# A change to a kernel

A Trainium2 kernel in raw Bass. Each change is traced through the code before it is run; then its result is given, and at the end why.

## The inputs

From the reference program:

~~~python
kernel_name = 'mk_recurrent_d1_jaxref_r8_0f5f28'
~~~

The reference program's inputs, by name, type and shape:

~~~text
L0_attn_hidden_states: float32 [2, 1024, 512]
L0_attn_Wqkv: float32 [1536, 512]
L0_attn_q_ln_w: float32 [512]
L0_attn_q_ln_b: float32 [512]
L0_attn_k_ln_w: float32 [512]
L0_attn_k_ln_b: float32 [512]
L0_attn_Wout: float32 [512, 512]
L0_ffn_gate_w: int32 [512, 1792]
L0_ffn_gate_z: int32 [4, 1792]
L0_ffn_gate_s: float32 [4, 1792]
L0_ffn_up_w: int32 [512, 1792]
L0_ffn_up_z: int32 [4, 1792]
L0_ffn_up_s: float32 [4, 1792]
L0_ffn_down_w: int32 [1792, 512]
L0_ffn_down_z: int32 [14, 512]
L0_ffn_down_s: float32 [14, 512]
~~~

## The kernel

This version passes the check below. Parts that the changes do not touch are left out, as marked.

~~~python
from contextlib import ExitStack
import concourse.bass as bass
from concourse import mybir
F32 = mybir.dt.float32
F32R = mybir.dt.float32r
BF16 = mybir.dt.bfloat16
I32 = mybir.dt.int32
ALU = mybir.AluOpType
ACT = mybir.ActivationFunctionType
AX = mybir.AxisListType
P = 128
BATCH, SEQ, D = 2, 1024, 512
HEADS, HD = 32, 16
INNER = 1792
TOK = BATCH * SEQ
TILES = TOK // P
KT = D // P
IT = INNER // P
GH = 4
GROUPS = HEADS // GH
NG = BATCH * GROUPS
QT = SEQ // P
VW = HD + 1
JOBS = 12
HALF = INNER // 2
NHALF = 2 * JOBS
CLIP = 8.0
EPS = 1e-5
# ... lines 29 to 34 stand in the diff
    x_t = x.rearrange("b (t p) d -> (b t) p d", p=P)
    out_t = out.rearrange("b (t p) d -> (b t) p d", p=P)
    with ExitStack() as ctx:
        def sem(name):
            return ctx.enter_context(nc.semaphore(name))
        def sb_in(c):
            return lambda name, shape, dt: c.enter_context(nc.sbuf_tensor(name, shape, dt))
        sb = sb_in(ctx)
        bank = [ctx.enter_context(nc.psum_tensor(f"bank{n}", [P, 512], F32)) for n in range(4)]
        pair = [ctx.enter_context(nc.psum_tensor(f"pair{n}", [P, 2, 512], F32)) for n in range(2)]
        wo_hi = sb("wo_hi", [P, KT, D], F32R)
        wo_lo = sb("wo_lo", [P, KT, D], F32R)
        ident = sb("ident", [P, P], F32)
# ... lines 48 to 53 stand in the diff
        mx1 = sb("mx1", [P, 2, GH, 4], F32)
        s_sb = sb("s_sb", [P, 4, 512], F32)
        xin_c = sb("xin_c", [P, 4, D], F32)
        oin_v = sb("oin_v", [P, QT * GH * VW], F32)
# ... lines 58 to 60 left out
        qs, ks = [as_slot(s_sb, b=2)], [as_slot(xin_c, b=1)[:, 0]]
        vs = [oin_v[:, :].rearrange("p (t w) -> p t w", t=QT)]
        oin = oin_v[:, 0:D]
        with ExitStack() as ca:
            sa = sb_in(ca)
            raw_qkv = sa("raw_qkv", [P, KT, 3 * D], F32)
            raw_out = sa("raw_out", [P, KT, D], F32)
            wq_hi = sa("wq_hi", [P, KT, 3 * D], F32R)
            wq_lo = sa("wq_lo", [P, KT, 3 * D], F32R)
            lnb = sa("lnb", [P, 4, D], F32)
            xin = sa("xin", [P, 2, D], F32)
            xn = sa("xn", [P, D], F32)
            xt_hi = sa("xt_hi", [P, 2, KT, P], F32R)
            xt_lo = sa("xt_lo", [P, 2, KT, P], F32R)
            qk = sa("qk", [P, 2, D], F32)
# ... lines 76 to 81 stand in the diff
            mvq = sa("mvq", [P, 2, 2], F32)
# ... lines 83 to 89 stand in the diff
            qs.append(sbb("qs1", [P, 2, GH, 512], BF16))
            ks.append(sbb("ks1", [P, GH, SEQ], BF16))
# ... lines 92 to 95 left out
            zst = sbb("zst", [P, HALF], F32)
            sst = sbb("sst", [P, HALF], F32)
# ... lines 98 to 101 left out
            rec = sbb("rec", [P, 2, 4, GH], F32)
        with ExitStack() as cc:
# ... lines 104 to 115 stand in the diff
        stk_in = [[sem(f"stk_in{n}_{b}") for b in range(2)] for n in range(2)]
        LOADS = (16 * 15, 16 * 14)
        def load(sp, i, s, b):
            cols = slice(b * 512, (b + 1) * 512)
            p0 = (i % 2) * 64
            for r, both in enumerate(((0, 0), (1, 0), (2, 0), (0, 1), (1, 1), (0, 2))):
                rows = slice(r * HD, (r + 1) * HD)
                src = stk[:, bass.ds(i // GROUPS, 1), bass.ds(p0, 64), bass.ds((i % GROUPS) // 2, 1), :, :]
# ... lines 124 to 147 left out
        PLACES = 3 * NSTEP
# ... lines 149 to 178 left out
        def at(x, last):
# ... lines 180 to 184 left out
        def take(dve, pc, b, n):
            qt, j, k0, w = pc
            src = b[:, 0:w]
            dst = mx0[:, j, qt:qt + 1] if qt < 4 else mx1[:, k0 // 512, j, qt - 4:qt - 3]
# ... lines 189 to 195 left out
        def score(pe, s, pc, b, n):
            qt, j, k0, w = pc
            if not (isinstance(n, int) and n < 3):
# ... lines 199 to 201 left out
        def over_halves(dve, n):
            dve.wait_ge(m_free, n)
# ... lines 204 to 209 stand in the diff
        x_stat, x_mv, x_var, x_rstd, xn_done = sem("x_stat"), sem("x_mv"), sem("x_var"), sem("x_rstd"), sem("xn_done")
        xt_ps, xhi_done, xlo_done = sem("xt_ps"), sem("xhi_done"), sem("xlo_done")
        proj_v, proj_q, proj_k = sem("proj_v"), sem("proj_q"), sem("proj_k")
        v_copy, v_clip, v_out = sem("v_copy"), sem("v_clip"), [sem(f"v_out{u}") for u in range(2)]
        qk_clip, qk_stat, qk_mv, qk_mid = sem("qk_clip"), sem("qk_stat"), sem("qk_mv"), sem("qk_mid")
        qk_var, qk_rstd, qk_ln = sem("qk_var"), sem("qk_rstd"), sem("qk_ln")
        qk_ps, part_h, part_r, part_m, part_l, part_out = (
            sem("qk_ps"), sem("part_h"), sem("part_r"), sem("part_m"), sem("part_l"), [sem(f"part_out{n}") for n in range(2)])
# ... lines 218 to 221 left out
        b_t = [pair[0][:, n, :] for n in range(2)]
# ... lines 223 to 232 left out
        with nc.Block() as block:
            @block.sync
            def _(sp):
                sp.dma_start(xin[:, 0, :], x_t[0]).then_inc(x_in[0], 16)
                for kt in range(KT):
                    sp.dma_start(raw_qkv[:, kt, :], wproj[kt, :, 0:3 * D]).then_inc(raw_in[kt], 16)
                    if kt == 0:
                        sp.dma_start(ident[:, :], ident_in).then_inc(cst_in, 16)
                        sp.dma_start(identb[:, :], identb_in).then_inc(cst_in, 16)
# ... lines 242 to 247 stand in the diff
                            sp.wait_ge(v_out[n], 8 * QT)
                            sp.wait_ge(part_out[n], 8 * QT)
# ... lines 250 to 285 left out
                def low(t, u, s):
                    for a in range(2):
                        pool.wait_ge(part_m, 2 * t + a + 1)
                        pool.tensor_tensor(parts[s][:, a, :, 2, u * P:(u + 1) * P],
                                           res[:, a, :].rearrange("p (k s) -> p k s", k=KT),
                                           parts[s][:, a, :, 1, u * P:(u + 1) * P], ALU.subtract).then_inc(part_l, 1)
# ... lines 292 to 317 left out
            def _(act):
# ... lines 319 to 345 left out
                def store_parts(c, s, need):
                    act.wait_ge(part_l, need)
                    for a in range(2):
                        dst = stk[a, bass.ds(c // 4, 1), :, :, :, bass.ds((c % 4) * 2 * P, 2 * P)]
                        act.dma_start(dst.rearrange("a p k w s -> (a p) (k w) s"),
                                     parts[s][:, a, :, :, :].rearrange("p k w s -> p (k w) s")).then_inc(part_out[s], 16)
                for kt in range(KT):
                    act.wait_ge(raw_in[kt], 16)
                    for cols in W_COLS:
                        act.activation(wq_hi[:, kt, cols], raw_qkv[:, kt, cols], ACT.Copy).then_inc(whi_done, 1)
                    if kt == 1:
                        x_hi(0, 0)
                def body(c, s, q, first, last):
                    for u in range(2):
                        t = 2 * c + u
# ... lines 361 to 366 stand in the diff
                            reused = u == 1 and not (isinstance(q, int) and q == 0)
                            split(t - 1, 1 - u, s if u == 1 else 1 - s, 16 * 2 * q if reused else None)
                        for kt in wo_parts(t):
                            act.wait_ge(wo_in, 16)
                            act.activation(wo_hi[:, kt, :], raw_out[:, kt, :], ACT.Copy).then_inc(wo_hi_done, 1)
# ... lines 372 to 496 left out
            def _(pe):
                def x_trans(t):
# ... lines 499 to 501 left out
                    for kt in range(KT):
                        mm = pe.transpose(b_xt[:, kt * P:(kt + 1) * P], xn[:, kt * P:(kt + 1) * P], ident[:, :])
                    mm.then_inc(xt_ps, 1)
                def project(t, u, n, b, done, free):
# ... lines 506 to 508 left out
                    cols = slice(n * D, (n + 1) * D)
                    for kt in range(KT):
                        if isinstance(t, int) and t < 1:
                            pe.wait_ge(wlo_done, 2 * kt + (1 if n == 2 else 2))
                        for i, (l, r) in enumerate(((xt_lo, wq_hi), (xt_hi, wq_lo), (xt_hi, wq_hi))):
                            mm = pe.matmul(b[:, :], l[:, u, kt, :], r[:, kt, cols],
                                           start=(kt == 0 and i == 0), stop=(kt == KT - 1 and i == 2))
                    mm.then_inc(done, 1)
                def qk_trans(t):
                    for a in range(2):
# ... lines 519 to 524 stand in the diff
                pe.wait_ge(cst_in, 32)
                x_trans(0)
                def body(c, s, q, first, last):
                    for u in range(2):
                        t = 2 * c + u
# ... lines 530 to 535 stand in the diff
                        project(t, u, 1, b_k, proj_k, (qk_clip, 2 * t))
                tile_pairs(pe, body)
                for n, pc in enumerate(EARLY):
# ... lines 539 to 547 left out
        xc_in, xuse_d, xuse_p = [sem(f"xc_in{n}") for n in range(4)], sem("xuse_d"), sem("xuse_p")
        def load_x(sp, b, u):
            sp.dma_start(xin_c[:, u, :], x_t[4 * b + u]).then_inc(xc_in[u], 16)
        mask_in = sem("mask_in")
        s_full = [sem(f"s_full{n}") for n in range(2)]
# ... lines 553 to 559 stand in the diff
        PV0 = 3
# ... lines 561 to 564 left out
        def groups(eng, body):
            with eng.Fori(0, NG // 2 - 1) as ip:
                for s in range(2):
                    body(2 * ip + s, s, ip, None)
            for s in range(2):
                body(NG - 2 + s, s, NG // 2 - 1, s == 1)
# ... lines 571 to 592 stand in the diff
                            load_x(sp, 0, u)
# ... lines 594 to 602 left out
            def _(pool):
                pool.sem_inc(ot_done, EXTRA)
                pool.sem_inc(pv_done, PV0)
                def chain(mx, n):
                    apart(pool, "pool")
                    pool.tensor_scalar(dneg[:, :], mx.rearrange("p j t -> p (j t)"), -1.0, None, ALU.mult).then_inc(d_chain, 1)
# ... lines 609 to 612 left out
                    pool.tensor_tensor(dres[:, :], dneg[:, :], d3[:, 0, :], ALU.subtract).then_inc(d_chain, 1)
                    pool.wait_ge(d_chain, 5 * n + 3)
                    apart(pool, "pool")
# ... lines 616 to 642 stand in the diff
                def send_d(s, b, done):
                    act.dma_start(qs[s][ROWS_MAX:ROWS, b, :, :].rearrange("a j (t c) -> a (j t) c", c=P), dt_sb[b][:, :])\
                       .then_inc(done, 16)
                def send_d1(s, count, n):
                    act.wait_ge(s_full[0], count)
                    act.activation(dt_sb[1][:, :], pair[0][0:48, 0, 0:P // 2].bitcast(BF16), ACT.Copy).then_inc(d_copied, 1)
                    act.wait_ge(d_copied, n)
                    send_d(s, 1, d1_in)
                def exps(i, e, p, last):
# ... lines 652 to 654 left out
                    act.activation(pr[e % 3][:, 2 * p:2 * p + 2, 0:w], pair[p][:, :, 0:w], ACT.Exp, scale=SCALE)\
                       .then_inc(exp_done, 1)
# ... lines 657 to 672 stand in the diff
                        if e == D1_AT + 1 and not last:
# ... lines 674 to 678 left out
                    if D1_AT == NSTEP - 1 and not last:
# ... lines 680 to 686 stand in the diff
                def normalise(i, k, last):
                    work, qb = ("O1", "O0")[k], 1 - k
                    dve.wait_ge(m_full, base(i) + at(work, last) + 1)
                    src = ring_bank(work, last)[:, :].rearrange("p (t j w) -> p t j w", t=4, j=GH)
                    dve.reciprocal(rec[:, k, :, :], src[:, :, :, HD]).then_inc(rec_done, 1)
                    dve.wait_ge(rec_done, 2 * i + k + 1)
                    dst = o_sb[:, bass.ds(i, 1), 4 * qb:4 * qb + 4, :].rearrange("p a t (j d) -> p (a t) j d", j=GH)
                    dve.tensor_tensor(dst, src[:, :, :, 0:HD], rec[:, k, :, :].unsqueeze(3).to_broadcast([P, 4, GH, HD]),
# ... lines 695 to 720 left out
            def _(pe):
# ... lines 722 to 753 left out
                def pv(i, s, e):
# ... lines 755 to 758 left out
                    for j in range(GH):
                        mm = pe.matmul(b_o[32 * j:32 * j + VW, c0:512], vs[s][:, kt, j * VW:(j + 1) * VW],
# ... lines 761 to 763 left out
                def trans_o(i, k, to):
                    pe.wait_ge(ot_done, EXTRA + 2 * i + k + 1)
                    for t in range(4):
                        mm = pe.transpose(to[:, t * P:(t + 1) * P], ot[:, t * P:(t + 1) * P], ident[:, :])
# ... lines 768 to 773 left out
                def body(i, s, ip, last):
                    for e in range(NSTEP):
# ... lines 776 to 781 left out
                        for h in range(3 * e, 3 * e + 3):
# ... lines 783 to 788 left out
                            for half in (0, 1):
                                if not last and (EARLY[LATER_KEYS], EARLY[0])[half] in plan[h]:
                                    pe.wait_ge(stk_in[1 - s][half], LOADS[half] * (ip + 1 + s))
# ... lines 792 to 794 left out
                        if e == D1_AT and not last:
                            pe.wait_ge(exp_done, 2 * NSTEP * i + 2 * e + 1)
                            trans_d(2 * i + 2, pair[0][:, 0, :], s_full[0])
# ... lines 798 to 818 stand in the diff
            body(NB - 1, True)
        with nc.Block() as block:
            @block.sync
            def _(sp):
# ... lines 823 to 825 left out
                def body(b, last):
# ... lines 827 to 833 left out
                    for u in range(4):
                        if last:
                            sp.wait_ge(*((y_add, u // 2 + 1) if u % 2 else (xuse_p, C_P + 4 * b + u // 2 + 1)))
                        else:
                            sp.wait_ge(xuse_p, C_P + 4 * b + u + 1)
                        sp.dma_start(out_t[4 * b + u], s_sb[:, u, :]).then_inc(o_stored[u], 16)
                blocks(sp, body)
                for n in range(4):
                    sp.wait_ge(o_stored[n], C_ST + 4 * TILES)
# ... lines 843 to 879 stand in the diff
                blocks(pool, body)
            @block.scalar
            def _(act):
                def copy(dst, src):
                    return act.activation(dst, src, ACT.Copy)
                def load_o(b, u):
                    act.wait_ge(o_tr, 4 * b + u + 1)
                    t = 4 * b + u
                    src = o_sb[:, bass.ds((t // QT) * GROUPS, GROUPS), bass.ds(t % QT, 1), :]
# ... lines 889 to 895 stand in the diff
                def copy_s(b, u):
# ... lines 897 to 955 stand in the diff
            def _(dve):
# ... lines 957 to 970 stand in the diff
                    dve.tensor_tensor(xc_lo[:, :, cols], pair[u // 2][:, u % 2, :].rearrange("p (k c) -> p k c", k=KT),
                                      xc_hi[:, :, cols].bitcast(F32), ALU.subtract).then_inc(xc_l, 1)
                for u in range(4):
# ... lines 974 to 991 stand in the diff
                    for u in range(4):
# ... lines 993 to 1075 stand in the diff
    def bits(a):
        return (np.ascontiguousarray(a, np.float32).view(np.uint32) >> 16).astype(np.uint16)
# ... lines 1078 to 1088 left out
    low = bf(slope - h - mid)
# ... lines 1090 to 1135 left out
~~~

## The check

Each version is built for the chip and then run in the instruction-level simulator with its race detector on. The run must end, and the outputs must be finite and agree with the reference within bounds. A version can fail by a data race, a semaphore race, a deadlock, NaN or inf, wrong values, a read of memory that it has not written, or a refusal by the build. The simulator fills memory that was never written with NaN and refuses most reads of bytes that still belong to an earlier tile. The race detector takes semaphore waits and drains, with what follows from them, as order. Queue order serves between TensorE's matmuls and transposes, except in the row-tile case below; on another engine it does not order a compute instruction's write after an earlier compute instruction's read, whatever the distance. It also counts as data races, when nothing orders them, two engines on one PSUM bank and 32-partition quadrant, reads included; two matmuls from different row tiles of one tiling mode into one bank and quadrant; and two Pool instructions in which different Q7 cores both read or both write the same 16 partitions, the cores being counted from each operand's start partition. A wait on an engine's compute instruction covers its earlier compute instructions. Most reads of SBUF or PSUM bytes last written under another tensor's name are refused, padding included.

## Change 1, to the kernel above

~~~diff
--- before.py
+++ after.py
@@ -29,6 +29,7 @@
 SCALE = HD ** -0.5
 ROWS_MAX = 108
 ROWS = 111
+SGU = 2 * KT * IT
 def build(nc, x, wproj, lnw, w_all, z_all, s_all, ident_in, identb_in, tri_in, behind_in, qrows, krows, out):
     stk = nc.dram_tensor("stk", [2, BATCH, P, KT, 3, SEQ], BF16).ap()
     vscr = nc.dram_tensor("vscr", [BATCH, QT, P, GROUPS, GH * VW], F32).ap()
@@ -48,6 +49,7 @@
         identb = sb("identb", [P, P], BF16)
         xmean = sb("xmean", [P, TILES], F32)
         xrstd = sb("xrstd", [P, TILES], F32)
+        sgu = sb("sgu", [P, SGU], F32)
         sg0 = sb("sg0", [P, 512], F32)
         tri = sg0
         mx0 = sb("mx0", [P, GH, 4], F32)
@@ -76,6 +78,7 @@
             res = sa("res", [P, 2, D], F32)
             parts = [sa(f"parts{n}", [P, 2, KT, 3, 2 * P], BF16) for n in range(2)]
             vst = sa("vst", [P, 2, HEADS, VW], F32)
+            sraw = sa("sraw", [P, P], F32)
             st6x = sa("st6x", [P, 6], F32)
             st6q = sa("st6q", [P, 2, 6], F32)
             mvx = sa("mvx", [P, 2, 2], F32)
@@ -83,7 +86,8 @@
             vex = sa("vex", [P, 3], F32)
             rsq = sa("rsq", [P, 2], F32)
             mhalf = sa("mhalf", [P, 1], F32)
-        w_f = sb("w_f", [P, JOBS * INNER], F32)
+        w_gu = sb("w_gu", [P, 2 * KT * INNER], F32R)
+        w_d = sb("w_d", [P, KT * INNER], F32)
         o_sb = sb("o_sb", [P, NG, QT, GH * HD], F32)
         with ExitStack() as cb:
             sbb = sb_in(cb)
@@ -104,12 +108,17 @@
             sc = sb_in(cc)
             xc_hi = sc("xc_hi", [P, KT, 512], F32R)
             xc_lo = sc("xc_lo", [P, KT, 512], F32R)
-            ws_hi = [sc(f"ws_hi{n}", [P, 3, 512], F32R) for n in range(2)]
-            ws_lo = [sc(f"ws_lo{n}", [P, 3, 512], F32R) for n in range(2)]
-            h_hi = [sc(f"h_hi{n}", [P, 512], F32R) for n in range(2)]
-            h_lo = [sc(f"h_lo{n}", [P, 512], F32R) for n in range(2)]
-            sg = [sg0, sc("sg1", [P, 512], F32)]
-            xnc = sc("xnc", [P, 2, D], F32)
+            wd_hi = [sc(f"wd_hi{n}", [P, 512], F32R) for n in range(2)]
+            wd_lo = [sc(f"wd_lo{n}", [P, 512], F32R) for n in range(2)]
+            acc = [[sc("gate0", [P, 512], F32), sc("gate1", [P, 512], F32)], [sc("up0", [P, 512], F32), sg0]]
+            h_hi = [sc(f"h_hi{n}", [P, 512], F32R) for n in range(3)]
+            h_lo = [sc(f"h_lo{n}", [P, 512], F32R) for n in range(3)]
+            xnc = [sc(f"xnc{n}", [P, D], F32) for n in range(2)]
+            with ExitStack() as c1:
+                sg = [sb_in(c1)(f"sg{n}", [P, 512], F32) for n in (1, 2)]
+                xnc += [sb_in(c1)(f"xnc{n}", [P, D], F32) for n in (2, 3)]
+            with ExitStack() as c2:
+                of_hi, of_lo = zip(*[[sb_in(c2)(f"{name}{n}", [P, 512], F32R) for name in ("of_hi", "of_lo")] for n in (1, 0)][::-1])
         passed = {kind: sem(f"passed_{kind}") for kind in ("pool", "dve", "pe", "sp")}
         def apart(eng, kind):
             eng.sem_inc(passed[kind], 1)
@@ -204,6 +213,7 @@
             dve.tensor_tensor(mx1[:, 0, :, :], mx1[:, 0, :, :], mx1[:, 1, :, :], ALU.max).then_inc(mx1_done, 1)
         raw_in, x_in = [sem(f"raw_in{kt}") for kt in range(KT)], [sem(f"x_in{u}") for u in range(2)]
         cst_in, lnw_in, wo_in = sem("cst_in"), sem("lnw_in"), sem("wo_in")
+        sraw_in, sgu_ps, sgu_done = sem("sraw_in"), sem("sgu_ps"), sem("sgu_done")
         wo_hi_done, wo_lo_done = sem("wo_hi_done"), sem("wo_lo_done")
         setup_done = sem("setup_done")
         whi_done, wlo_done = sem("whi_done"), sem("wlo_done")
@@ -242,6 +252,7 @@
                         sp.dma_start(xin[:, 1, :], x_t[1]).then_inc(x_in[1], 16)
                 sp.dma_start(lnb[:, :, :], lnw.rearrange("(a n) d -> a n d", a=1).to_broadcast([P, 4, D]))\
                   .then_inc(lnw_in, 16)
+                sp.dma_start(sraw[0:SGU, :], s_all[0:2 * KT * 2, :].rearrange("h (i p) -> (h i) p", p=P)).then_inc(sraw_in, 16)
                 def body(c, s, q, first, last):
                     if last:
                         for n in range(2):
@@ -361,6 +372,9 @@
                         copy_v(t, u, c)
                         if not (last and u == 1):
                             x_hi(t + 1, 1 - u)
+                        if first and u == 0:
+                            act.wait_ge(sgu_ps, 1)
+                            act.activation(sgu[:, :], b_t[1][:, 0:SGU], ACT.Copy).then_inc(sgu_done, 1)
                         if u == 1 and not first:
                             store_parts(c - 1, 1 - s, 4 * c)
                         if not (first and u == 0):
@@ -519,6 +533,8 @@
                         pe.wait_ge(qk_ln, 2 * t + a + 1)
                         if not (isinstance(t, int) and t < 1):
                             pe.wait_ge(part_r, 2 * t - 1 + a)
+                        elif a == 1:
+                            pe.wait_ge(sgu_done, 1)
                         for kt in range(KT):
                             mm = pe.transpose(b_t[a][:, kt * P:(kt + 1) * P], qk[:, a, kt * P:(kt + 1) * P], ident[:, :])
                         mm.then_inc(qk_ps, 1)
@@ -530,6 +546,9 @@
                         project(t, u, 2, b_v, proj_v, (v_copy, t))
                         if not (last and u == 1):
                             x_trans(t + 1)
+                        if first and u == 0:
+                            pe.wait_ge(sraw_in, 16)
+                            pe.transpose(b_t[1][:, 0:SGU], sraw[0:SGU, :], ident[0:SGU, 0:SGU]).then_inc(sgu_ps, 1)
                         project(t, u, 0, b_q, proj_q, (qk_clip, 2 * t - 1))
                         if not (first and u == 0):
                             qk_trans(t - 1)
@@ -553,7 +572,12 @@
         exp_done, pv_done = sem("exp_done"), sem("pv_done")
         d_chain, d_copied, d0_in, d1_in = sem("d_chain"), sem("d_copied"), sem("d0_in"), sem("d1_in")
         ot_done, rec_done, o_clear = sem("ot_done"), sem("rec_done"), sem("o_clear")
-        z_in, z_conv, z_sub, z_mul = sem("z_in"), sem("z_conv"), sem("z_sub"), sem("z_mul")
+        z_in, z_conv, z_sub, w_ready = sem("z_in"), sem("z_conv"), sem("z_sub"), sem("w_ready")
+        Z_IN = (32, 64, 112)
+        def half_of(ip, n):
+            return (2 * ip, 2 * ip + 1, 2 * NHALF // 3 + ip)[n]
+        def w_half(ip, n):
+            return w_d[:, bass.ds(ip * HALF, HALF)] if n == 2 else sst[:, :]
         USES = (NSTEP + 1, NSTEP)
         D1_USE = D1_AT + 1
         EXTRA = 1
@@ -571,22 +595,24 @@
         with nc.Block() as block:
             @block.sync
             def _(sp):
-                def half_job(jj):
-                    if not (isinstance(jj, int) and jj == 0):
-                        sp.wait_ge(z_mul, jj)
+                def half_job(ip, n):
+                    jj = half_of(ip, n)
+                    if not (isinstance(ip, int) and 3 * ip + n == 0):
+                        sp.wait_ge(w_ready, 3 * ip + n)
                     sp.dma_start(zst[:, :].bitcast(I32), z_all[bass.ds(jj, 1), :].to_broadcast([P, HALF])).then_inc(z_in, 16)
-                    sp.dma_start(sst[:, :], s_all[bass.ds(jj, 1), :].to_broadcast([P, HALF])).then_inc(z_in, 16)
-                    sp.dma_start(w_f[:, bass.ds(jj * HALF, HALF)].bitcast(I32), w_all[bass.ds(jj, 1)].rearrange("a p c -> (a p) c"))\
+                    if n == 2:
+                        sp.dma_start(sst[:, :], s_all[bass.ds(jj, 1), :].to_broadcast([P, HALF])).then_inc(z_in, 16)
+                    sp.dma_start(w_half(ip, n).bitcast(I32), w_all[bass.ds(jj, 1)].rearrange("a p c -> (a p) c"))\
                       .then_inc(z_in, 16)
                 sp.dma_start(behind[:, :], behind_in).then_inc(mask_in, 16)
                 for b in (1, 0):
                     load(sp, 1, 1, b)
-                half_job(0)
+                half_job(0, 0)
                 def body(i, s, ip, last):
                     if s == 1:
-                        half_job(3 * ip + 2)
+                        half_job(ip, 2)
                     if not last:
-                        half_job(3 * ip + (1, 3)[s])
+                        half_job(*((ip, 1), (ip + 1, 0))[s])
                     else:
                         sp.wait_ge(pv_done, PV0 + NSTEP * i)
                         for u in range(4):
@@ -616,27 +642,31 @@
                     pool.tensor_copy(d3[:, 1, :], dres[:, :]).then_inc(d_chain, 1)
                     pool.wait_ge(d_chain, 5 * n + 4)
                     pool.tensor_tensor(d3[:, 2, :], dres[:, :], d3[:, 1, :], ALU.subtract).then_inc(d_chain, 1)
-                def job(jj):
-                    w = w_f[:, bass.ds(jj * HALF, HALF)]
-                    pool.wait_ge(z_conv, jj + 1)
+                def job(ip, n):
+                    w = w_half(ip, n)
+                    pool.wait_ge(z_conv, 3 * ip + n + 1)
                     apart(pool, "pool")
+                    if n < 2:
+                        pool.tensor_tensor(w_gu[:, bass.ds(half_of(ip, n) * HALF, HALF)], w, zst[:, :], ALU.subtract)\
+                            .then_inc(w_ready, 1)
+                        return
                     pool.tensor_tensor(w, w, zst[:, :], ALU.subtract).then_inc(z_sub, 1)
-                    pool.wait_ge(z_sub, jj + 1)
+                    pool.wait_ge(z_sub, ip + 1)
                     apart(pool, "pool")
-                    pool.tensor_tensor(w, w, sst[:, :], ALU.mult).then_inc(z_mul, 1)
+                    pool.tensor_tensor(w, w, sst[:, :], ALU.mult).then_inc(w_ready, 1)
                 pool.wait_ge(mx1_done, 1)
                 chain(mx1[:, 0, :, :], 0)
                 def body(i, s, ip, last):
                     pool.wait_ge(m_free, base(i) + at(LATE[-1], last) + 1)
                     pool.wait_ge(s_full[0], USES[0] * i + 1)
                     chain(mx0[:, :, :], 2 * i + 1)
-                    job(3 * ip + (0, 2)[s])
+                    job(ip, (0, 2)[s])
                     if not last:
                         pool.wait_ge(mx1_done, i + 2)
                         pool.wait_ge(m_full, base(i) + at("D0", last) + 1)
                         chain(mx1[:, 0, :, :], 2 * i + 2)
                     if s == 0:
-                        job(3 * ip + 1)
+                        job(ip, 1)
                 groups(pool, body)
             @block.scalar
             def _(act):
@@ -657,16 +687,16 @@
                 def copy_o(i, k):
                     act.wait_ge(pv_done, PV0 + NSTEP * i + (FIRST, NSTEP)[k])
                     act.activation(ot[:, :], b_o[:, :], ACT.Copy).then_inc(ot_done, 1)
-                def convert(jj):
-                    w = w_f[:, bass.ds(jj * HALF, HALF)]
-                    act.wait_ge(z_in, 48 * jj + 48)
+                def convert(ip, n):
+                    w = w_half(ip, n)
+                    act.wait_ge(z_in, Z_IN[2] * ip + Z_IN[n])
                     act.activation(w, w.bitcast(I32), ACT.Copy)
                     act.activation(zst[:, :], zst[:, :].bitcast(I32), ACT.Copy).then_inc(z_conv, 1)
                 send_d1(0, 1, 1)
                 def body(i, s, ip, last):
                     for e in range(NSTEP):
                         if e == JOB_AT:
-                            convert(3 * ip + (0, 2)[s])
+                            convert(ip, (0, 2)[s])
                         if e == D0_AT + 2:
                             act.wait_ge(m_free, base(i) + at("D0", last) + 1)
                             send_d(s, 0, d0_in)
@@ -680,7 +710,7 @@
                         send_d1(1 - s, full_d1(i), i + 2)
                     copy_o(i, 1)
                     if s == 0:
-                        convert(3 * ip + 1)
+                        convert(ip, 1)
                 groups(act, body)
             @block.vector
             def _(dve):
@@ -798,21 +828,27 @@
                     pv(i, s, NSTEP - 1)
                     ring(i, s, tail[BEFORE:], last)
                 groups(pe, body)
-        def w_cols(n, it):
-            rows = w_f[:, n * KT * INNER:(n + 1) * KT * INNER].rearrange("p (k c) -> p k c", k=KT)
-            return rows[:, :, it * P:(it + 1) * P]
+        def w_col(n, k, it):
+            at = (n * KT + k) * INNER + it * P
+            return w_gu[:, at:at + P]
+        def scale_of(n, k, it):
+            at = (n * KT + k) * IT + it
+            return sgu[:, at:at + 1]
         def w_down(it):
-            return w_f[:, 2 * KT * INNER + it * D:2 * KT * INNER + (it + 1) * D]
+            return w_d[:, it * D:(it + 1) * D]
         o_in, o_tr, o_hi, o_lo, s_proj, s_cp = sem("o_in"), sem("o_tr"), sem("o_hi"), sem("o_lo"), sem("s_proj"), sem("s_cp")
         xc_tr, xc_h, xc_l = sem("xc_tr"), sem("xc_h"), sem("xc_l")
-        wg_hi, wg_lo, wd_hi, wd_lo = sem("wg_hi"), sem("wg_lo"), sem("wd_hi"), sem("wd_lo")
+        wd_high, wd_low = sem("wd_high"), sem("wd_low")
+        ev_first, ev_add = sem("ev_first"), sem("ev_add")
         gu_done, silu_done, h_mul, hh_done, hl_done, down_done = (
             sem("gu_done"), sem("silu_done"), sem("h_mul"), sem("hh_done"), sem("hl_done"), sem("down_done"))
         y_sum, y_silu, y_mul, y_add = sem("y_sum"), sem("y_silu"), sem("y_mul"), sem("y_add")
         o_stored = [sem(f"o_stored{n}") for n in range(4)]
         y = bank
         NB = TOK // 512
-        C_P, C_OTR, C_YS, C_HL, C_ST = 4, 1, 4, 2, 16
+        C_P, C_OTR, C_YS, C_HL, C_ST, C_D, C_YM = 4, 1, 4, 2, 16, 3, 4
+        GB = [pair[n // 2][:, n % 2, :] for n in range(4)]
+        NJ = 2 * KT
         def blocks(eng, body):
             with eng.Fori(0, NB - 1) as b:
                 body(b, False)
@@ -843,37 +879,25 @@
             @block.gpsimd
             def _(pool):
                 for s_, n in ((xuse_p, C_P), (o_tr, C_OTR), (y_silu, C_YS), (hl_done, C_HL),
+                              (down_done, C_D), (y_mul, C_YM),
                               *((o_stored[n], C_ST) for n in range(4))):
                     pool.sem_inc(s_, n)
-                def low(dst, src, hi):
-                    return pool.tensor_tensor(dst, src, hi.bitcast(F32), ALU.subtract)
-                def w_gu(b, it):
-                    s = it % 2
-                    pool.wait_ge(wg_hi, IT * b + it + 1)
-                    for n in range(2):
-                        mm = low(ws_lo[s][:, n, :].rearrange("p (k c) -> p k c", k=KT), w_cols(n, it),
-                                 ws_hi[s][:, n, :].rearrange("p (k c) -> p k c", k=KT))
-                    mm.then_inc(wg_lo, 1)
-                def w_d(b, it):
-                    s = it % 2
-                    pool.wait_ge(wd_hi, IT * b + it + 1)
-                    low(ws_lo[s][:, 2, :], w_down(it), ws_hi[s][:, 2, :]).then_inc(wd_lo, 1)
-                w_gu(0, 0)
-                w_gu(0, 1)
-                w_d(0, 0)
+                def h_low(b, it):
+                    pool.wait_ge(hh_done, IT * b + it + 1)
+                    pool.tensor_tensor(h_lo[it % 3][:, :], acc[0][it % 2][:, :], h_hi[it % 3][:, :].bitcast(F32), ALU.subtract)\
+                        .then_inc(hl_done, 1)
+                def w_low(b, it):
+                    pool.wait_ge(wd_high, IT * b + it + 1)
+                    pool.tensor_tensor(wd_lo[it % 2][:, :], w_down(it), wd_hi[it % 2][:, :].bitcast(F32), ALU.subtract)\
+                        .then_inc(wd_low, 1)
                 def body(b, last):
                     for it in range(IT):
-                        if it + 2 < IT:
-                            w_gu(b, it + 2)
-                        elif not last:
-                            w_gu(b + 1, it + 2 - IT)
-                        if it + 1 < IT:
-                            w_d(b, it + 1)
-                        elif not last:
-                            w_d(b + 1, 0)
+                        h_low(b, it)
+                        w_low(b, it)
                     for u in range(4):
                         if last and u % 2:
                             continue
+                        pool.wait_ge(y_mul, C_YM + 4 * b + u + 1)
                         pool.wait_ge(y_mul, 4 * b + u + 1)
                         pool.wait_ge(xc_in[u], 32 * b + (32 if last else 48))
                         pool.tensor_tensor(s_sb[:, u, :], s_sb[:, u, :], xin_c[:, u, :], ALU.add).then_inc(xuse_p, 1)
@@ -889,7 +913,9 @@
                     copy(oin[:, :].rearrange("p (g a w) -> p g a w", g=GROUPS, a=1), src).then_inc(o_in, 1)
                 def hi_o(b, u):
                     act.wait_ge(o_tr, C_OTR + 4 * b + u + 1)
-                    copy(h_hi[u % 2][:, :], pair[1][:, u % 2, :]).then_inc(o_hi, 1)
+                    if u == 1:
+                        act.wait_ge(y_mul, C_YM + 4 * b)
+                    copy(of_hi[u % 2][:, :], y[(u + 2) % 4][:, :]).then_inc(o_hi, 1)
                 def hi_x(b, u):
                     act.wait_ge(xc_tr, 4 * b + u + 1)
                     copy(xc_hi[:, :, u * P:(u + 1) * P], pair[u // 2][:, u % 2, :].rearrange("p (k c) -> p k c", k=KT)).then_inc(xc_h, 1)
@@ -897,59 +923,56 @@
                     act.wait_ge(s_proj, 4 * b + u + 1)
                     act.wait_ge(o_stored[u], 16 * b + 16)
                     copy(s_sb[:, u, :], y[u][:, :]).then_inc(s_cp, 1)
-                def w_gu(b, it):
-                    for n in range(2):
-                        mm = copy(ws_hi[it % 2][:, n, :].rearrange("p (k c) -> p k c", k=KT), w_cols(n, it))
-                    mm.then_inc(wg_hi, 1)
-                def w_d(b, it):
-                    if it > 1 or (it == 0 and not isinstance(b, int)):
-                        act.wait_ge(down_done, IT * b + it - 1)
-                    copy(ws_hi[it % 2][:, 2, :], w_down(it)).then_inc(wd_hi, 1)
-                w_gu(0, 0)
+                def first(b, it, n):
+                    act.wait_ge(hl_done, IT * b + it + 1)
+                    act.wait_ge(gu_done, IT * NJ * b + NJ * it + n + 1)
+                    act.activation(acc[n][it % 2][:, :], GB[n], ACT.Copy, scale=scale_of(n, 0, it)).then_inc(ev_first, 1)
+                def silu(b, it):
+                    act.wait_ge(ev_add, (NJ - 2) * (IT * b + it) + NJ - 3)
+                    act.activation(acc[0][it % 2][:, :], acc[0][it % 2][:, :], ACT.Silu).then_inc(silu_done, 1)
+                def h_high(b, it):
+                    act.wait_ge(h_mul, IT * b + it + 1)
+                    act.wait_ge(down_done, C_D + IT * b + it - 2)
+                    copy(h_hi[it % 3][:, :], acc[0][it % 2][:, :]).then_inc(hh_done, 1)
+                def w_high(b, it):
+                    act.wait_ge(down_done, C_D + IT * b + it - 1)
+                    copy(wd_hi[it % 2][:, :], w_down(it)).then_inc(wd_high, 1)
                 for u in range(4):
                     hi_x(0, u)
                 load_o(0, 0)
-                w_gu(0, 1)
-                w_d(0, 0)
                 def body(b, last):
-                    load_o(b, 1)
-                    hi_o(b, 0)
-                    load_o(b, 2)
-                    hi_o(b, 1)
-                    copy_s(b, 0)
-                    load_o(b, 3)
-                    hi_o(b, 2)
-                    copy_s(b, 1)
-                    hi_o(b, 3)
-                    copy_s(b, 2)
-                    copy_s(b, 3)
-                    for it in range(IT):
-                        act.wait_ge(gu_done, IT * b + it + 1)
-                        act.wait_ge(hl_done, IT * b + it + 1)
-                        act.activation(sg[it % 2][:, :], pair[it % 2][:, 0, :], ACT.Silu).then_inc(silu_done, 1)
-                        if it + 2 < IT:
-                            w_gu(b, it + 2)
-                        elif it + 2 == IT and not last:
-                            w_gu(b + 1, 0)
-                        act.wait_ge(h_mul, IT * b + it + 1)
-                        if it > 1:
-                            act.wait_ge(down_done, IT * b + it - 1)
-                        copy(h_hi[it % 2][:, :], sg[it % 2][:, :]).then_inc(hh_done, 1)
-                        if it + 1 < IT:
-                            w_d(b, it + 1)
-                        elif not last:
-                            for u in range(4):
-                                hi_x(b + 1, u)
-                            load_o(b + 1, 0)
-                            w_gu(b + 1, 1)
-                            w_d(b + 1, 0)
+                    for it in range(IT + 1):
+                        if it > 0:
+                            silu(b, it - 1)
+                        if 1 <= it <= 2:
+                            copy_s(b, 2 * it - 2)
+                        if it < IT:
+                            for n in range(2):
+                                first(b, it, n)
+                        if it < 2:
+                            hi_o(b, 2 * it)
+                            load_o(b, 2 * it + 1)
+                        if it == 0:
+                            hi_o(b, 1)
+                            load_o(b, 2)
+                        else:
+                            h_high(b, it - 1)
+                            if it <= 2:
+                                copy_s(b, 2 * it - 1)
+                            if it == 1:
+                                hi_o(b, 3)
+                            w_high(b, it - 1)
+                    if not last:
+                        for u in range(4):
+                            hi_x(b + 1, u)
+                        load_o(b + 1, 0)
                     for u in range(4):
                         if u < 3:
                             act.wait_ge(y_sum, 3 * b + u + 1)
                         else:
-                            act.wait_ge(down_done, IT * b + IT)
+                            act.wait_ge(down_done, C_D + IT * b + IT)
                         if u > 1:
-                            act.wait_ge(y_mul, 4 * b + u - 1)
+                            act.wait_ge(y_mul, C_YM + 4 * b + u - 1)
                         act.activation(sg[u % 2][:, :], y[u][:, :], ACT.Silu).then_inc(y_silu, 1)
                 blocks(act, body)
             @block.vector
@@ -957,14 +980,11 @@
                 def norm(b, u, loaded):
                     t = 4 * b + u
                     dve.wait_ge(xc_in[u], loaded)
-                    if u > 1:
-                        dve.wait_ge(xc_tr, 4 * b + u - 1)
-                    dve.tensor_scalar(xnc[:, u % 2, :], xin_c[:, u, :], xmean[:, bass.ds(t, 1)], xrstd[:, bass.ds(t, 1)],
+                    dve.tensor_scalar(xnc[u][:, :], xin_c[:, u, :], xmean[:, bass.ds(t, 1)], xrstd[:, bass.ds(t, 1)],
                                       ALU.subtract, ALU.mult).then_inc(xuse_d, 1)
                 def lo_o(b, u):
                     dve.wait_ge(o_hi, 4 * b + u + 1)
-                    dve.tensor_tensor(h_lo[u % 2][:, :], pair[1][:, u % 2, :], h_hi[u % 2][:, :].bitcast(F32), ALU.subtract)\
-                       .then_inc(o_lo, 1)
+                    dve.tensor_tensor(of_lo[u % 2][:, :], y[(u + 2) % 4][:, :], of_hi[u % 2][:, :].bitcast(F32), ALU.subtract).then_inc(o_lo, 1)
                 def lo_x(b, u):
                     dve.wait_ge(xc_h, 4 * b + u + 1)
                     cols = slice(u * P, (u + 1) * P)
@@ -974,18 +994,32 @@
                     norm(0, u, 16)
                 for u in range(4):
                     lo_x(0, u)
+                def add(b, it, j):
+                    n, k = j % 2, j // 2
+                    dve.wait_ge(gu_done, IT * NJ * b + NJ * it + j + 1)
+                    if k == 1:
+                        dve.wait_ge(ev_first, 2 * (IT * b + it) + n + 1)
+                    else:
+                        dve.wait_ge(ev_add, (NJ - 2) * (IT * b + it) + j - 3)
+                    a = acc[n][it % 2][:, :]
+                    dve.scalar_tensor_tensor(out=a, in0=GB[j % 4], scalar=scale_of(n, k, it), in1=a, op0=ALU.mult, op1=ALU.add)\
+                       .then_inc(ev_add, 1)
+                def gate(b, it):
+                    dve.wait_ge(silu_done, IT * b + it + 1)
+                    dve.wait_ge(ev_add, (NJ - 2) * (IT * b + it + 1))
+                    a = acc[0][it % 2][:, :]
+                    dve.tensor_tensor(a, a, acc[1][it % 2][:, :], ALU.mult).then_inc(h_mul, 1)
                 def body(b, last):
-                    for u in range(4):
-                        lo_o(b, u)
                     for it in range(IT):
-                        s = it % 2
-                        dve.wait_ge(silu_done, IT * b + it + 1)
-                        dve.tensor_tensor(sg[s][:, :], pair[s][:, 1, :], sg[s][:, :], ALU.mult).then_inc(h_mul, 1)
-                        dve.wait_ge(hh_done, IT * b + it + 1)
-                        dve.tensor_tensor(h_lo[s][:, :], sg[s][:, :], h_hi[s][:, :].bitcast(F32), ALU.subtract).then_inc(hl_done, 1)
-                        if it >= IT - 2 and not last:
-                            for u in range(2 * (it - IT + 2), 2 * (it - IT + 3)):
-                                norm(b + 1, u, 32 * b + 32)
+                        if it > 0:
+                            gate(b, it - 1)
+                        for j in range(2, NJ):
+                            add(b, it, j)
+                            if it < 2 and j in (3, 5):
+                                lo_o(b, 2 * it + (j - 3) // 2)
+                        if not last and it >= IT - 4:
+                            norm(b + 1, it - IT + 4, 32 * b + 32)
+                    gate(b, IT - 1)
                     if not last:
                         for u in range(4):
                             lo_x(b + 1, u)
@@ -993,83 +1027,110 @@
                         dve.wait_ge(y_silu, C_YS + 4 * b + u + 1)
                         dve.tensor_tensor(s_sb[:, u, :], sg[u % 2][:, :], s_sb[:, u, :], ALU.mult).then_inc(y_mul, 1)
                         if last and u % 2:
-                            dve.wait_ge(y_mul, 4 * b + u + 1)
+                            dve.wait_ge(y_mul, C_YM + 4 * b + u + 1)
                             dve.wait_ge(xc_in[u], 32 * b + 32)
                             dve.tensor_tensor(s_sb[:, u, :], s_sb[:, u, :], xin_c[:, u, :], ALU.add).then_inc(y_add, 1)
                 blocks(dve, body)
             @block.tensor
             def _(pe):
                 def trans_o(b, u):
-                    if u == 0:
-                        pe.wait_ge(xc_l, 4 * b + 4)
                     pe.wait_ge(o_in, 4 * b + u + 1)
-                    if u > 1:
-                        pe.wait_ge(o_lo, 4 * b + u - 1)
+                    if u < 2:
+                        pe.wait_ge(y_silu, 4 * b + u + 3)
+                    else:
+                        pe.wait_ge(s_cp, 4 * b + u - 1)
                     for k in range(KT):
-                        mm = pe.transpose(pair[1][:, u % 2, k * P:(k + 1) * P], oin[:, k * P:(k + 1) * P], ident[:, :])
+                        mm = pe.transpose(y[(u + 2) % 4][:, k * P:(k + 1) * P], oin[:, k * P:(k + 1) * P], ident[:, :])
                     mm.then_inc(o_tr, 1)
                 def trans_x(b, u):
                     pe.wait_ge(xuse_d, 4 * b + u + 1)
-                    if not isinstance(b, int) and u % 2 == 0:
-                        pe.wait_ge(h_mul, IT * b - 1 + u // 2)
+                    if not isinstance(b, int) or b > 0:
+                        pe.wait_ge(ev_add, (NJ - 2) * IT * b + u - 3)
                     for k in range(KT):
-                        mm = pe.transpose(pair[u // 2][:, u % 2, k * P:(k + 1) * P], xnc[:, u % 2, k * P:(k + 1) * P], ident[:, :])
+                        mm = pe.transpose(GB[u][:, k * P:(k + 1) * P], xnc[u][:, k * P:(k + 1) * P], ident[:, :])
                     mm.then_inc(xc_tr, 1)
                 def terms(l_hi, l_lo, r_hi, r_lo):
                     return (l_lo, r_hi), (l_hi, r_lo), (l_hi, r_hi)
-                def s_project(b, u):
-                    pe.wait_ge(o_lo, 4 * b + u + 1)
-                    pe.wait_ge(y_silu, 4 * b + u + 1)
-                    for k in range(KT):
+                def s_project(b, u, half):
+                    if half == 0:
+                        pe.wait_ge(o_lo, 4 * b + u + 1)
+                        pe.wait_ge(y_silu, 4 * b + u + 1)
+                    for k in (2 * half, 2 * half + 1):
                         cols = slice(k * P, (k + 1) * P)
-                        for n, (l, r) in enumerate(terms(h_hi[u % 2][:, cols], h_lo[u % 2][:, cols], wo_hi[:, k, :], wo_lo[:, k, :])):
+                        for n, (l, r) in enumerate(terms(of_hi[u % 2][:, cols], of_lo[u % 2][:, cols], wo_hi[:, k, :], wo_lo[:, k, :])):
                             mm = pe.matmul(y[u][:, :], l, r, start=(k == 0 and n == 0), stop=(k == KT - 1 and n == 2))
-                    mm.then_inc(s_proj, 1)
-                def gate_up(b, it):
-                    s = it % 2
-                    pe.wait_ge(wg_lo, IT * b + it + 1)
-                    if it == 1:
-                        pe.wait_ge(o_lo, 4 * b + 4)
-                    elif it > 1:
-                        pe.wait_ge(h_mul, IT * b + it - 1)
-                    for g in range(2):
-                        for k in range(KT):
-                            cols = slice(k * P, (k + 1) * P)
-                            for n, (l, r) in enumerate(terms(ws_hi[s][:, g, cols], ws_lo[s][:, g, cols], xc_hi[:, k, :], xc_lo[:, k, :])):
-                                mm = pe.matmul(pair[s][:, g, :], l, r, start=(k == 0 and n == 0), stop=(k == KT - 1 and n == 2))
-                    mm.then_inc(gu_done, 1)
-                def down(b, it):
-                    s = it % 2
+                    if half == 1:
+                        mm.then_inc(s_proj, 1)
+                def gate_up(b, it, pair_of):
+                    for j in (2 * pair_of, 2 * pair_of + 1):
+                        n, k = j % 2, j // 2
+                        if j < 4:
+                            if it > 0:
+                                pe.wait_ge(ev_add, (NJ - 2) * (IT * b + it - 1) + j + 3)
+                            elif j == 0:
+                                pe.wait_ge(xc_l, 4 * b + 4)
+                        elif j < 6:
+                            pe.wait_ge(ev_first, 2 * (IT * b + it) + j - 3)
+                        else:
+                            pe.wait_ge(ev_add, (NJ - 2) * (IT * b + it) + j - 5)
+                        w = w_col(n, k, it)
+                        pe.matmul(GB[j % 4], w, xc_lo[:, k, :], start=True, stop=False)
+                        pe.matmul(GB[j % 4], w, xc_hi[:, k, :], start=False, stop=True).then_inc(gu_done, 1)
+                def down(b, it, t):
+                    if t == 0:
+                        pe.wait_ge(wd_low, IT * b + it + 1)
+                        pe.wait_ge(hl_done, C_HL + IT * b + it + 1)
                     if it == 0:
-                        pe.wait_ge(s_cp, 4 * b + 4)
-                    pe.wait_ge(wd_lo, IT * b + it + 1)
-                    pe.wait_ge(hl_done, C_HL + IT * b + it + 1)
-                    for t in range(4):
-                        cols = slice(t * P, (t + 1) * P)
-                        for n, (l, r) in enumerate(terms(h_hi[s][:, cols], h_lo[s][:, cols], ws_hi[s][:, 2, :], ws_lo[s][:, 2, :])):
-                            mm = pe.matmul(y[t][:, :], l, r, start=(it == 0 and n == 0), stop=(it == IT - 1 and n == 2))
-                        if it == IT - 1 and t < 3:
-                            mm.then_inc(y_sum, 1)
-                    mm.then_inc(down_done, 1)
+                        pe.wait_ge(s_cp, 4 * b + t + 1)
+                    cols = slice(t * P, (t + 1) * P)
+                    for n, (l, r) in enumerate(terms(h_hi[it % 3][:, cols], h_lo[it % 3][:, cols], wd_hi[it % 2][:, :], wd_lo[it % 2][:, :])):
+                        mm = pe.matmul(y[t][:, :], l, r, start=(it == 0 and n == 0), stop=(it == IT - 1 and n == 2))
+                    if it == IT - 1 and t < 3:
+                        mm.then_inc(y_sum, 1)
+                    if t == 3:
+                        mm.then_inc(down_done, 1)
                 for u in range(4):
                     trans_x(0, u)
                 def body(b, last):
+                    gate_up(b, 0, 0)
                     trans_o(b, 0)
-                    gate_up(b, 0)
+                    gate_up(b, 0, 1)
                     trans_o(b, 1)
-                    s_project(b, 0)
+                    gate_up(b, 0, 2)
+                    s_project(b, 0, 0)
+                    gate_up(b, 0, 3)
+                    s_project(b, 0, 1)
+                    gate_up(b, 1, 0)
                     trans_o(b, 2)
-                    s_project(b, 1)
+                    s_project(b, 1, 0)
+                    gate_up(b, 1, 1)
+                    s_project(b, 1, 1)
+                    gate_up(b, 1, 2)
                     trans_o(b, 3)
-                    s_project(b, 2)
-                    s_project(b, 3)
-                    for it in range(IT):
-                        if it + 1 < IT:
-                            gate_up(b, it + 1)
-                        elif not last:
-                            for u in range(4):
-                                trans_x(b + 1, u)
-                        down(b, it)
+                    s_project(b, 2, 0)
+                    gate_up(b, 1, 3)
+                    s_project(b, 2, 1)
+                    gate_up(b, 2, 0)
+                    s_project(b, 3, 0)
+                    gate_up(b, 2, 1)
+                    s_project(b, 3, 1)
+                    gate_up(b, 2, 2)
+                    down(b, 0, 0)
+                    down(b, 0, 1)
+                    gate_up(b, 2, 3)
+                    down(b, 0, 2)
+                    down(b, 0, 3)
+                    for it in range(3, IT):
+                        for t in range(4):
+                            gate_up(b, it, t)
+                            down(b, it - 2, t)
+                    for t in range(4):
+                        down(b, IT - 2, t)
+                    if not last:
+                        for u in range(4):
+                            trans_x(b + 1, u)
+                    for t in range(4):
+                        down(b, IT - 1, t)
                 blocks(pe, body)
 def _constants():
     import numpy as np
~~~

### Trace

1. Hunks in order.
- `SGU` = 2·4·14 = 112; `sgu` [128,112], outermost.
- `sraw` [128,128] in scope `ca`.
- `w_f` (86016 B) becomes `w_gu` F32R (57344 B) plus `w_d` F32 (28672 B).
- Scope `cc`: `wd_hi/lo`, `acc` (with `acc[1][1]` = `sg0`), triple `h_hi/lo`, `xnc0/1`; sibling scopes `c1` (sg1, sg2, xnc2, xnc3) and `c2` (of_hi1, of_lo1, of_hi0, of_lo0).
- Phase A: `sraw` DMA, transpose into `b_t[1]`, copy to `sgu`; `sraw_in`, `sgu_ps`, `sgu_done`.
- Phase B: `half_job`, `job`, `convert` take `(ip, n)`; `w_ready`, `Z_IN`.
- Phase C: `GB` banks, `ev_first`, `ev_add`, `wd_high`, `wd_low`, presets `C_D`=3, `C_YM`=4; the Pool, ACT, DVE and PE bodies rewritten.

2. Space. The weights keep their 86016 B. Scope `cc` goes from 16+24+8+2+4 = 54 KiB to 16+8+6+12+4+8 = 54 KiB. `sgu` adds 448 B to every phase, `sraw` 512 B to phase A. The totals cannot be formed because allocations are left out.

3. `sgu`. 16 rows × 896/128 = 16·7 = 112 rows, row index (n·4+k)·14+it, matching `scale_of`. The transpose waits `sraw_in`, the copy waits `sgu_ps`, and `qk_trans(0)` at a=1 waits `sgu_done` before rewriting `b_t[1]`. Does ACT reading `b_t[1]` collide with `b_t[0]`? They are different banks of `pair[0]`.

4. Phase B counts. The order per ip is n=0,1,2 with 2, 2, 3 DMAs: 32, 64, 112, as in `Z_IN`. Each `half_job` waits `w_ready` ≥ 3ip+n, so only one job is in flight and `sst` and `zst` are free. On the last pair ip=7: `half_job(7,1)` at s=0 (`last` False), `half_job(7,2)` at s=1. `half_of(7,2)` = 16+7 = 23 < 24. Zero-subtracted integers go to `w_gu` through a Pool write; the earlier code had Pool writing F32R `ws_lo`, and neither operand is PSUM.

5. Aliases. `c1` and `c2` both open at one address: sg1↔of_hi1, sg2↔of_lo1, xnc2↔of_hi0, xnc3↔of_lo0.
- `hi_o(b,1)` overwrites sg1 after `y_mul` ≥ 4+4b, so all previous DVE multiplies have read `sg`. `lo_o(b,1)` inherits this through `o_hi`.
- `hi_o(b,0)` overwrites xnc2 after `o_tr` from `trans_o(b,0)`, which PE issues after `trans_x(b,·)`, so the wait covers those reads. `lo_o(b,0)` inherits it.
- `norm(b+1,2)` at it=12 follows adds that waited `gu_done`, later on PE than `s_project(b,3)`.
- The final silu writes `sg` after `y_sum`, also later than `s_project`.
- Each name is written in full before its read.

6. `GB` reuse, 6 adds per `it`. For j<4 the previous readers are adds j+4 of it−1, count 6(it−1)+j+3, as waited. j=4,5 wait `ev_first` 2it+1, 2it+2. j=6,7 wait `ev_add` 6it+1, 6it+2, the adds j=2,3. At it=0, `xc_l` ≥ 4b+4 covers `lo_x` and, through `xc_h`, `hi_x`. `trans_x(b,u)` waits 84b+u−3, i.e. adds j=4..7 of it=13 (counts 81..84 for b=1). Each matches.

7. `acc` chain. add k=1 waits `ev_first`; add j≥4 waits count j−3, which is add j−2. `silu` waits 6it+5, add j=6. `gate` waits 6it+6. `first(it)` waits `hl_done` ≥ 14b+it+1; with preset 2 that is `h_low(it−2)`, which follows `gate(it−2)` through `hh_done` and `h_mul`, freeing both slots. `h_high(it)` waits 3+it−2, real count it−2, i.e. `down(it−3)`. `w_high(it)` needs `down(it−2)`. `w_low` and `h_low` inherit these.

8. `y` banks. `trans_o(b,0)` into y[2] waits `y_silu` 4b+3, preset 4, the prior block's silu u=2. `s_project(b,2)` into y[2] waits `o_lo` 4b+3, covering `lo_o(b,0)`. `trans_o(b,2)` into y[0] waits `s_cp` 4b+1. Is `down(b,0,0)` into y[0] clear of `hi_o`/`lo_o(b,2)`? `s_project(b,2,0)` earlier on PE waited `o_lo` 4b+3; y[1] likewise through `s_project(b,3,0)`. `hi_o(b,2)` writes of_hi0 after `o_tr` of `trans_o(b,2)`, issued after `s_project(b,0,1)`.

9. Deadlock, b=0.
- PE it=0: `gate_up(0,0)`, then ACT `first`×2, `trans_o 0` (needs `load_o(0,0)`, done), `hi_o 0`, `load_o 1`, `trans_o 1`, `hi_o 1`. DVE adds 2,3, `lo_o 0`, adds 4,5, `lo_o 1`, adds 6,7 all receive their inputs.
- it=1: `silu(0)`, `copy_s 0`, `first`; PE `trans_o 2`; ACT `hi_o 2`, `load_o 3`, `h_high 0`, `copy_s 1` after `s_project(1,1)`; `trans_o 3`, `hi_o 3`; DVE `lo_o 3` after add 5, and `gate_up(1,3)` needs only adds 2,3.
- it=2: `copy_s 2`, `first`, `h_high 1`, `copy_s 3` after `s_project(3,1)`; `w_high(1)` needs real count 0. `down(0,t)` has `s_cp` t+1.
- Steady: `w_high(it−1)` needs `down(it−3)`, issued during `gate_up(it−1)`. `down(it−2)` needs `w_high(it−2)`, earlier on ACT.
- Tail: ACT runs `w_high(13)` (needs `down(11)`), then `hi_x`; PE `down(12)`, `trans_x`, `down(13)`. No cycle forms.

10. Pool across blocks. `h_low(b+1,0)` comes after the Pool final adds of b, which wait `y_mul` and `xc_in` 32b+48. `copy_s(b+1,0)` waits the store, which waits `xuse_p`. Those depend only on block b work and the SP load, whose lines are left out. The two `y_mul` waits are harmless: the second is weaker.

11. Pool neighbours. `h_low` and `w_low` both span partitions 0–127 from start 0, so each core keeps its own 16 partitions. In `job` n<2 the `apart` call stays.

12. `xnc` without the removed `xc_tr` wait. Four slots now exist. `norm(b+1,0)` at it=10 follows `gu_done` waits that cover `trans_x(b,·)`. In the prologue there is no reuse.

13. `sg0` doubles as `tri` and, possibly, other phase B data; `first(0,1,1)` writes it in a later block under the same tensor name before any add reads it. `add` has one PSUM input and SBUF operands starting at partition 0, which is legal. The read `w_col` of F32R as the stationary operand holds small integers, so dropping the low term loses nothing, provided the quantised range is small; those lines are left out.

14. `s_sb` multiply: DVE reads `s_sb` after `y_silu`, on ACT later than `copy_s`. `oin` reload: `load_o(b,u)` waits `o_tr` 4b+u+1, preset 1, the transpose u−1. `load_o(b+1,0)` waits 4b+5, the transpose (b,3).

15. No fault was found in the printed lines. The riskiest new access is `hi_o(b,1)` overwriting sg1's bytes, closed by `act.wait_ge(y_mul, C_YM + 4 * b)`. What remains open is the few hundred bytes of growth and the SP lines left out. The version is expected to pass.

Verdict before the run: it passes the check (chance of passing: 66 in 100).

### Result

The version passed the check. It also gave the right result on a Trainium2 chip.

## Why change 1 passed

A near version failed with a data race:

~~~text
RaceCondition: Single-core race (core 0)
WRITE(of_hi0) without proper synchronization with prior op READ(sg2) which is DVE instruction #1779, but this WRITE is only synchronized with DVE instructions through #1777.
Prior Instruction I-7756 : DVE TensorTensor wait:S[y_silu]>=R[DVE_tmp_7753] out=[dt.float32@s_sb_set+1536:[[2048, 128], [1, 512]]] in=[dt.float32@sg2_set:[[512, 128], [1, 512]], dt.float32@s_sb_set+1536:[[2048, 128], [1, 512]]] op=AluOpType.mult  update:S[y_mul]++1
[cut]
~~~

From that version to this one:

~~~diff
--- before.py
+++ after.py
@@ -119,6 +119,5 @@
                 xnc += [sb_in(c1)(f"xnc{n}", [P, D], F32) for n in (2, 3)]
             with ExitStack() as c2:
-                of_hi = [sb_in(c2)(f"of_hi{n}", [P, 512], F32R) for n in (1, 0)][::-1]
-                of_lo = [sb_in(c2)(f"of_lo{n}", [P, 512], F32R) for n in (1, 0)][::-1]
+                of_hi, of_lo = zip(*[[sb_in(c2)(f"{name}{n}", [P, 512], F32R) for name in ("of_hi", "of_lo")] for n in (1, 0)][::-1])
         passed = {kind: sem(f"passed_{kind}") for kind in ("pool", "dve", "pe", "sp")}
         def apart(eng, kind):
~~~

The weak place is the overlay of scopes `c1` and `c2`, which share addresses. Allocation order decides which `of_*` tile lands on which `sg` or `xnc` tile.

The near version allocated of_hi1, of_hi0, of_lo1, of_lo0, so `of_hi0` lay on `sg2`, as the message names. `hi_o(b, 0)` writes `of_hi0` after only `act.wait_ge(o_tr, C_OTR + 4 * b + u + 1)`. The previous block's multiply at u=3 reads `sg[1]`, which is `sg2`. The last ACT wait on `y_mul`, `C_YM + 4 * b + u - 1` at u=3, covers only the multiplies u=0 and u=1. The message shows DVE #1779 reading `sg2`, with the write ordered only through #1777. The rule comes from the check: a write after another engine's read needs order from semaphore waits or drains, with what follows from them.

The `zip` line allocates of_hi1, of_lo1, of_hi0, of_lo0. Both `sg` tiles now lie under the slot-1 tiles, first written at u=1 behind `act.wait_ge(y_mul, C_YM + 4 * b)`, which covers all four multiplies; `lo_o` inherits that order through `o_hi`. The slot-0 tiles lie on `xnc2` and `xnc3`, last read by `trans_x`, which TensorE issues before the transposes that raise `o_tr`. The near version on a chip is not run.

The trace in hindsight. Step 5 decided it: it read the allocation order as sg1↔of_hi1, sg2↔of_lo1, xnc2↔of_hi0, xnc3↔of_lo0 and closed each pair with its wait. The near version's message confirms that the two scopes overlay in allocation order.



Step 2 formed no space total, step 10 rested on left-out SP lines, and step 13 rested on the unseen range of the quantised weights and on other uses of `sg0`. The pass settles that the space fits, that the SP waits form no cycle, and that the single weight term stays within bounds for these inputs.

To carry over. When tiles in sibling allocation scopes share addresses, list the pairs in allocation order, and check for each new tile that its first writer waits on the last reader of the tile beneath it. A wait placed on a later slot only, such as `if u == 1`, does not cover the writes issued before it, so it holds only for an order that puts the guarded tiles under slots first written behind it.
